# A change to a kernel

A Trainium2 kernel in raw Bass. Each change is traced through the code before it is run; then its result is given, and at the end why.

## The inputs

From the reference program:

~~~python
kernel_name = 'mk_audio_tower_d1_tok_audfeat512_r4_bc9121'
~~~

The reference program's inputs, by name, type and shape:

~~~text
x: float32 [64, 375, 8]
L0_tok_W: float32 [128, 128]
L0_tok_b: float32 [128]
L0_attn_gamma: float32 [128]
L0_attn_beta: float32 [128]
L0_attn_w_qkv: float32 [128, 384]
L0_attn_res_kernel: float32 [8, 1, 33, 1]
L0_attn_w_out: float32 [128, 128]
L0_attn_b_out: float32 [128]
L0_ffn_gate_w: float32 [128, 8]
L0_ffn_gate_b: float32 [8]
L0_ffn_w1: float32 [8, 128, 256]
L0_ffn_b1: float32 [8, 256]
L0_ffn_w2: float32 [8, 256, 128]
L0_ffn_b2: float32 [8, 128]
~~~

## The kernel

This version passes the check below. Parts that the changes do not touch are left out, as marked.

~~~python
import concourse.bass as bass
from concourse import mybir
from contextlib import ExitStack
F32 = mybir.dt.float32
U32 = mybir.dt.uint32
ALU = mybir.AluOpType
ACT = mybir.ActivationFunctionType
AX = mybir.AxisListType
RMAX = bass.bass_isa.ReduceOp.max
B, L, C = 64, 375, 8
PATCH, STRIDE = 16, 8
D = PATCH * C
NP = (L - PATCH) // STRIDE + 1
HEADS, DH = 8, 16
M = D // 2
PAD = -NP % M
KER = 33
ITERS = 6
EXPERTS, HID = 8, 256
EPS = 1e-5
NS = NP + 1
HALF = 64
BB = 8
UN = BB // 2
BLOCKS = B // BB
TT = 120
TILES = BB * NP // TT
TN = NP // TILES
BT = TILES * TT
BTP = BT + 8
GR = 4
SL = 2 * UN
# ... lines 33 to 42 left out
NG = 4
SLOTS = GR * SL
POINTS = 2 * ITERS
LEAD, TRAIL = (0, 1), (2, 3)
STEPS = BLOCKS * EXPERTS
IDLE = ITERS
BEGIN = ITERS
TAIL = BLOCKS * ITERS
LOOPED = TAIL - BEGIN
CN_ME, CN_MO, CN_ROW, CN_COL, CN_EPS, CN_EPS2, CN_IOTA, CN_W = 128, 129, 130, 131, 132, 133, 134, 144
def wait(eng, sem, value):
    if isinstance(value, int) and value <= 0:
        return
    eng.wait_ge(sem, value)
def wait_apart(eng, met, *waits):
    waits = [(s, v if isinstance(v, int) else eng.to_reg(v)) for s, v in waits]
    eng.wait_ge(*met)
    for s, v in waits:
        wait(eng, s, v)
class Steps:
    def __init__(self, eng, sem, per, met):
        self.eng, self.sem, self.per, self.met, self.base, self.k = eng, sem, per, met, 0, 0
    def start(self, block):
        self.base, self.k = block * self.per, 0
    def done(self, ins, apart=False):
        ins.then_inc(self.sem, 1)
        self.k += 1
        if apart:
            wait_apart(self.eng, self.met, (self.sem, self.base + self.k))
        else:
            self.eng.wait_ge(self.sem, self.base + self.k)
    def end(self):
        assert self.k == self.per, self.k
def tower(nc, x, tok_w, tok_b, gamma, beta, w_qkv, res_k, w_out, b_out, gate_w, gate_b, w1, b1, w2, b2,
          consts, scratch, out):
    ctx = ExitStack()
    with ctx:
        def sb(name, shape, dt=F32):
            return ctx.enter_context(nc.sbuf_tensor(name, shape, dt))
        def sem(name):
            return ctx.enter_context(nc.semaphore(name))
        bank = [ctx.enter_context(nc.psum_tensor(f"bank{i}", [128, 512], F32)) for i in range(8)]
        cn = sb("cn", [128, CN_W])
        ident = cn[:, 0:128]
# ... lines 87 to 94 left out
        kpad = sb("kpad", [HEADS, 2 * NP + 1])
        band = sb("band", [128, HEADS, NS])
        bands = sb("bands", [128, HEADS, NS])
        gw_sb = sb("gw_sb", [D, EXPERTS])
        gb_sb = sb("gb_sb", [128, EXPERTS])
        w1_sb = sb("w1_sb", [D, EXPERTS, HID])
        w2_sb = sb("w2_sb", [128, 2 * EXPERTS, D])
        b1_rows = sb("b1_rows", [2 * EXPERTS, 128])
        b1_sb = sb("b1_sb", [128, 2 * EXPERTS])
        b2_sb = sb("b2_sb", [EXPERTS, D])
        resid = sb("resid", [TT, BLOCKS * TILES, D])
# ... lines 106 to 110 left out
        patT = sb("patT", [D, BTP])
# ... lines 112 to 121 left out
        normT = sb("normT", [D, BB, HALF])
        qeo = sb("qeo", [D, BB, 2, NS])
        kT = sb("kT", [D, BB, NS])
        E = [sb(f"E{i}", [128, SL, NS]) for i in range(2)]
        X = [sb(f"X{i}", [128, SL, HALF]) for i in range(2)]
# ... lines 127 to 139 left out
            return [whole[:, CUT[g]:CUT[g + 1], :] for g in range(NG)]
        P, Q, W, T, PF = part("P"), part("Q"), part("W"), part("T"), part("PF")
        gv = sb("gv", [128, SLOTS, DH])
        bv = sb("bv", [128, UN, D])
        O = sb("O", [128, UN, D])
# ... lines 145 to 151 stand in the diff
        topi = sb("topi", [TT, TILES, 8], U32)
        topf = sb("topf", [TT, TILES, 8])
        oh1 = sb("oh1", [TT, TILES, EXPERTS])
        oh2 = sb("oh2", [TT, TILES, EXPERTS])
        dl = sb("dl", [TT, TILES, EXPERTS])
        ex = sb("ex", [TT, TILES, EXPERTS])
# ... lines 158 to 167 stand in the diff
        s_init, s_psum = sem("s_init"), sem("s_psum")
        s_pat, s_pt, s_patT, s_h, s_h0 = sem("s_pat"), sem("s_pt"), sem("s_patT"), sem("s_h"), sem("s_h0")
        s_mv, s_var, s_rstd, s_x1, s_res = sem("s_mv"), sem("s_var"), sem("s_rstd"), sem("s_x1"), sem("s_res")
        s_nm, s_nt, s_normT = sem("s_nm"), sem("s_nt"), sem("s_normT")
        s_q, s_k, s_v, s_qk, s_vals, s_vx = sem("s_q"), sem("s_k"), sem("s_v"), sem("s_qk"), sem("s_vals"), sem("s_vx")
        s_s, s_sub, s_ex, s_norm, s_x = sem("s_s"), sem("s_sub"), sem("s_ex"), sem("s_norm"), sem("s_x")
        s_mx, s_turner = sem("s_mx"), sem("s_turner")
        s_xt, s_xte, s_g, s_gram, s_cs = sem("s_xt"), sem("s_xte"), sem("s_g"), sem("s_gram"), sem("s_cs")
        s_d1, s_d2, s_hb = sem("s_d1"), sem("s_d2"), sem("s_hb")
        s_den, s_den2, s_lamc, s_dd, s_dmax, s_es = (sem("s_den"), sem("s_den2"), sem("s_lamc"), sem("s_dd"),
                                                      sem("s_dmax"), sem("s_es"))
        s_p0 = [sem(f"s_p0{g}") for g in range(NG)]
        s_p = [sem(f"s_p{g}") for g in range(NG)]
        s_pp = [sem(f"s_pp{g}") for g in range(NG)]
        s_w = [sem(f"s_w{g}") for g in range(NG)]
        s_qs = [sem(f"s_qs{g}") for g in range(NG)]
# ... lines 184 to 189 stand in the diff
        s_mv2, s_var2, s_rstd2, s_xn, s_xnt, s_xnT = (sem("s_mv2"), sem("s_var2"), sem("s_rstd2"), sem("s_xn"),
                                                     sem("s_xnt"), sem("s_xnT"))
        s_gt, s_dl, s_exg, s_wt, s_wtt, s_wT, s_b2, s_acc = (sem("s_gt"), sem("s_dl"), sem("s_exg"), sem("s_wt"),
                                                            sem("s_wtt"), sem("s_wT"), sem("s_b2"), sem("s_acc"))
# ... lines 194 to 200 stand in the diff
        def over_blocks(eng, body):
            body(0)
            with eng.Fori(1, BLOCKS - 1) as blk:
                body(blk)
            body(BLOCKS - 1)
        def turned_of(blk):
            return blk - 1 if 0 <= blk - 1 < BLOCKS else None
        def expert_step(i):
# ... lines 209 to 214 stand in the diff
            return (t // POINTS, t % POINTS // 2, t % 2) if 0 <= t < BLOCKS * POINTS else None
        def rows3(ap, blk, n):
            return ap[:, bass.ds(blk * n, n), :]
        @block.sync
        def _(sp):
            def load_patches(blk):
                wait(sp, s_pt, blk)
                for t in range(TILES):
                    src = bass.AP(tensor=x.tensor, offset=blk * (BB * L * C) + t * (TN * STRIDE * C),
                                  ap=[[L * C, BB], [STRIDE * C, TN], [1, D]])
                    sp.dma_start(pat[:, t, :], src).then_inc(s_pat, 16)
            load_patches(0)
            sp.dma_start(kraw[:, :], res_k.rearrange("h a k b -> h (a k b)")).then_inc(s_kraw, 16)
            load_patches(1)
            sp.wait_ge(s_kpad, 2)
            sp.dma_start(scratch[:, :], kpad[:, :]).then_inc(s_scr, 16)
            sp.wait_ge(s_scr, 16)
            for lo, _ in halves:
                src = bass.AP(tensor=scratch.tensor, offset=0, ap=[[1, NS], [2 * NP + 1, HEADS], [1, NS]])
# ... lines 234 to 266 stand in the diff
            def roots(blk):
                wait_apart(pool, (s_cn, 16), (s_mv, blk + 1), (s_nm, blk))
                pool.tensor_scalar(sd[:, 0, :], mv[:, :, 1], EPS, None, ALU.add).then_inc(s_var, 1)
                pool.tensor_scalar(sd[:, 1, :], mv[:, :, 1], 1.0 + EPS, EPS * EPS, ALU.mult, ALU.add).then_inc(s_var, 1)
                pool.wait_ge(s_var, 2 * blk + 2)
                pool.tensor_tensor(out=rstd[:, :, :], in0=sd[:, :, :], in1=half[:, :, :], op=ALU.pow).then_inc(s_rstd, 1)
            def residual(blk):
                wait_apart(pool, (s_cn, 16), (s_h0, blk + 1), (s_rstd, blk + 1))
                for t in range(TILES):
                    ins = pool.tensor_scalar(x1[:, t, :], h0[:, t, :], mv[:, t, 0:1], rstd[:, 0, t:t + 1],
                                             ALU.subtract, ALU.mult)
                ins.then_inc(s_x1, 1)
                pool.tensor_tensor(out=h0b[:, :, :], in0=h0[:, :, :],
                                   in1=bout_sb[0:TT, :].unsqueeze(1).broadcast_to([TT, TILES, D]),
                                   op=ALU.add).then_inc(s_hb, 1)
                pool.wait_ge(s_hb, blk + 1)
                pool.wait_ge(s_x1, blk + 1)
                pool.tensor_tensor(out=rows3(resid, blk, TILES), in0=h0b[:, :, :], in1=x1[:, :, :],
                                   op=ALU.add).then_inc(s_res, 1)
            def values(blk, g):
                i = blk * GR + g
                pool.wait_ge(s_vals, blk + 1)
                wait(pool, s_g, 2 * i - 2)
                src = vals[:, bass.ds(blk * UN, UN), 2 * DH * g:2 * DH * (g + 1)]
                pool.tensor_copy(XT[g % 2][:, :, 0:DH].rearrange("p (u a) d -> p u a d", a=2),
                                 src.rearrange("p u (a d) -> p u a d", a=2)).then_inc(s_vx, 1)
            def scale_rows(blk, g):
                i = blk * GR + g
                pool.wait_ge(s_norm, i + 1)
                wait(pool, s_xt, i - 1)
                pool.tensor_tensor(out=X[g % 2][:, :, 0:NS], in0=E[g % 2][:, :, :],
                                   in1=ri[g % 2][:, :].unsqueeze(2).broadcast_to([128, SL, NS]),
                                   op=ALU.mult).then_inc(s_x, 1)
                pool.tensor_tensor(out=rowsum[:, bass.ds(i * SL, SL)], in0=rs[g % 2][:, :],
                                   in1=ri[g % 2][:, :], op=ALU.mult).then_inc(s_d2, 1)
            def columns(i, b):
                pool.wait_ge(s_xte, i + 1)
                pool.tensor_copy(colsum[:, bass.ds(i * SL, SL)], XT[b][:, :, NY]).then_inc(s_cs, 1)
            pool.wait_ge(s_init, N_INIT)
# ... lines 306 to 310 left out
            pool.dma_start(gb_sb[:, :], gate_b.partition_broadcast(128)).then_inc(s_wc, 16)
            pool.dma_start(w1_sb[:, :, :], w1.rearrange("e h f -> h e f")).then_inc(s_wc, 16)
            pool.dma_start(w2_sb[:, :, :], w2.rearrange("e (c f) h -> f (e c) h", c=2)).then_inc(s_wc, 16)
            pool.dma_start(b1_rows[:, :], b1.rearrange("e (c f) -> (e c) f", c=2)).then_inc(s_wc, 16)
            pool.dma_start(b2_sb[:, :], b2).then_inc(s_wc, 16)
# ... lines 316 to 333 left out
            def next_p(blk, g):
                lo, hi = blk * SLOTS + CUT[g], blk * SLOTS + CUT[g + 1]
                pool.tensor_tensor(out=P[g], in0=gram[:, lo:hi, DH:NY],
                                   in1=lamc[:, 0:1].unsqueeze(2).broadcast_to([128, hi - lo, NS]),
                                   op=ALU.mult).then_inc(s_p0[g], 1)
            def linear_term(blk, k, g):
                n = blk * ITERS + k
                pool.wait_ge(s_qs[g], n + 1)
                pool.wait_ge(s_w[g], n + 1)
                wait(pool, s_p[g], n)
                pool.tensor_tensor(out=T[g], in0=Q[g], in1=W[g], op=ALU.add).then_inc(s_t[g], 1)
            def root2(blk):
                pool.wait_ge(s_mv2, blk + 1)
                wait(pool, s_xn, blk)
                pool.tensor_scalar(sd2, mv2[:, :, 1], EPS, None, ALU.add).then_inc(s_var2, 1)
# ... lines 349 to 351 left out
            for blk in range(BLOCKS + 2):
                for j in range(POINTS):
# ... lines 354 to 357 left out
                    for g in range(NG):
                        step = step_of(blk, j, g)
                        if step and step[1:] == (ITERS - 1, 0) and step[0] + 1 < BLOCKS:
                            next_p(step[0] + 1, g)
                    if j == 4 and turned_of(blk) is not None:
                        root2(turned_of(blk))
        @block.scalar
        def _(act):
            act.dma_start(cn[:, :], consts).then_inc(s_cn, 16)
            act.dma_start(tokw_sb[:, :], tok_w).then_inc(s_wa, 16)
            act.dma_start(tokb_sb[:, :], tok_b.partition_broadcast(128)).then_inc(s_wa, 16)
# ... lines 369 to 371 left out
            act.dma_start(bout_sb[:, :], b_out.partition_broadcast(128)).then_inc(s_wa, 16)
            act.dma_start(wout_sb[:, :], w_out).then_inc(s_wb, 16)
            def patches(blk):
                act.wait_ge(s_pt, blk + 1)
                wait(act, s_h, blk)
                act.activation(patT[:, 0:BT], bank[0][:, 0:BT], ACT.Copy).then_inc(s_patT, 1)
            def normed(blk):
                act.wait_ge(s_nt, blk + 1)
                wait(act, s_v, blk)
                act.activation(normT[:, :, 1:NS].rearrange("p b (t n) -> p b t n", t=TILES),
                               bank[0][:, 0:BT].rearrange("p (t b n) -> p b t n", t=TILES, b=BB),
                               ACT.Identity, bias=bet_sb[:, 0:1], scale=gam_sb[:, 0:1]).then_inc(s_normT, 1)
            def queries_keys(blk):
                q = bank[2][:, 0:BW].rearrange("p (b n) -> p b n", b=BB)
                act.wait_ge(s_q, blk + 1)
                act.activation(qeo[:, :, 0, :], q, ACT.Copy, scale=cn[:, CN_ME:CN_ME + 1]).then_inc(s_qk, 1)
                act.activation(qeo[:, :, 1, :], q, ACT.Copy, scale=cn[:, CN_MO:CN_MO + 1]).then_inc(s_qk, 1)
                act.wait_ge(s_k, blk + 1)
                act.activation(kT[:, :, :], bank[3][:, 0:BW].rearrange("p (b n) -> p b n", b=BB),
                               ACT.Copy).then_inc(s_qk, 1)
            def values(blk):
                act.wait_ge(s_v, blk + 1)
                act.activation(rows3(vals, blk, UN), bank[0][:, :].rearrange("p (u d) -> p u d", u=UN),
                               ACT.Copy).then_inc(s_vals, 1)
            def exps(i, b):
                act.wait_ge(s_sub, i + 1)
                act.activation(E[b][:, :, :], E[b][:, :, :], ACT.Exp).then_inc(s_ex, 1)
            turned = bank[6][:, 0:SL * NZ].rearrange("p (s n) -> p s n", s=SL)
            def xt_out(i, b):
                act.wait_ge(s_xt, i + 1)
                wait(act, s_cs, i - 1)
                wait(act, s_g, 2 * i - 2)
                act.activation(XT[b][:, :, DH:NY + 1], turned, ACT.Copy,
                               scale=cn[:, CN_ROW:CN_ROW + 1]).then_inc(s_xte, 1)
            def gram_out(i):
                act.wait_ge(s_g, 2 * i + 2)
                to = rows3(gram, i, SL).rearrange("p (s a) n -> p s a n", a=2)
                act.activation(to[:, :, 0, :], bank[7][:, 0:SL // 2 * NY].rearrange("p (s n) -> p s n", n=NY),
                               ACT.Copy).then_inc(s_gram, 1)
                for here, there in swaps:
                    act.activation(to[here, :, 1, :], bank[1][there, 0:SL // 2 * NY].rearrange("p (s n) -> p s n", n=NY),
                                   ACT.Copy).then_inc(s_gram, 1)
            act.wait_ge(s_cn, 16)
            act.wait_ge(s_wa, 16 * N_WA)
            act.wait_ge(s_init, N_FIRST)
# ... lines 417 to 442 left out
            body(BLOCKS - 2, ahead=False)
            body(BLOCKS - 1, more=False, ahead=False)
            last = BLOCKS * GR - 1
            gram_out(last - 1)
            xt_out(last, last % 2)
# ... lines 448 to 454 stand in the diff
                    act.activation(P[g], gram[:, CUT[g]:CUT[g + 1], DH:NY], ACT.Copy,
                                   scale=lamc[:, 0:1]).then_inc(s_p0[g], 1)
            def scaled(blk, k, g):
                n = blk * ITERS + k
                if k == 0:
                    act.wait_ge(s_p0[g], blk + 1)
                else:
                    act.wait_ge(s_p[g], n)
                wait(act, s_t[g], n)
                for to, fro in swaps:
                    ins = act.activation(Q[g][to, :, :], P[g][fro, :, :], ACT.Copy, scale=T_IN)
# ... lines 466 to 473 stand in the diff
                act.activation(xnF[:, 0:BT], bank[4][:, 0:BT], ACT.Copy).then_inc(s_xnF, 1)
            def values_out(blk):
                wait(act, s_r, 2 * blk)
                act.activation(gv[:, :, :], gram[:, blk * SLOTS:(blk + 1) * SLOTS, 0:DH], ACT.Copy).then_inc(s_gv, 1)
                act.activation(bv[:, :, :], vals[:, blk * UN:(blk + 1) * UN, :], ACT.Copy).then_inc(s_gv, 1)
            def gate_exp(blk):
                act.wait_ge(s_dl, blk + 1)
                act.activation(ex[:, :, :], dl[:, :, :], ACT.Exp).then_inc(s_exg, 1)
            def attention_rows(blk):
                act.wait_ge(s_ot, blk + 1)
                act.activation(OT[:, 0:BT].rearrange("p (t b n) -> p b t n", t=TILES, b=BB),
# ... lines 485 to 500 stand in the diff
            for g in LEAD:
                scaled(0, 0, g)
            for blk in range(PASSES):
                c = turned_of(blk)
                for j in range(POINTS):
                    if c is not None and j == 6 and blk < BLOCKS:
                        xn_here(c)
                    for n, g in enumerate((0, 2, 1, 3)):
# ... lines 509 to 517 stand in the diff
                        elif j == 6:
                            if blk == BLOCKS:
                                xn_here(c)
                            xn_out(c)
                        elif j == 8:
# ... lines 523 to 530 stand in the diff
                dve.memset(bk[:, :], 0.0).then_inc(s_psum, 1)
            dve.memset(kpad[:, :], 0.0).then_inc(s_kpad, 1)
            dve.wait_ge(s_kraw, 16)
            dve.wait_ge(s_kpad, 1)
            first = NP - KER // 2
            dve.tensor_copy(kpad[:, first:first + KER], kraw[:, :]).then_inc(s_kpad, 1)
# ... lines 537 to 541 left out
            for a, (lo, hi) in enumerate(halves):
                weight = cn[lo:hi, CN_ROW:CN_ROW + 1]
                dve.tensor_scalar(turner[lo:hi, a * NZ:a * NZ + NS], ident[lo:hi, lo:hi], weight, None,
                                  ALU.mult).then_inc(s_turner, 1)
                dve.tensor_tensor(out=turner[lo:hi, a * NZ + NS:a * NZ + NZ], in0=weight, in1=weight,
                                  op=ALU.mult).then_inc(s_turner, 1)
# ... lines 548 to 555 left out
            def ln_apply(dst, src, m, r):
                for t in range(TILES):
                    ins = dve.tensor_scalar(dst[:, t, :], src(t), m[:, t, 0:1], r[:, t:t + 1],
                                            ALU.subtract, ALU.mult)
                return ins
            def embed(blk):
                a1.start(blk)
                dve.wait_ge(s_h, blk + 1)
                wait(dve, s_res, blk)
                dve.tensor_tensor(out=h0[:, :, :],
                                  in0=bank[2][0:TT, 0:TILES * D].rearrange("p (t d) -> p t d", t=TILES),
                                  in1=tokb_sb[0:TT, :].unsqueeze(1).broadcast_to([TT, TILES, D]),
                                  op=ALU.add).then_inc(s_h0, 1)
                dve.wait_ge(s_h0, blk + 1)
                ln_stats(lambda t: h0[:, t, :], stats, mv, a1).then_inc(s_mv, 1)
            def norms(blk):
                dve.wait_ge(s_rstd, blk + 1)
                wait(dve, s_nt, blk)
                ln_apply(nm, lambda t: h0[:, t, :], mv, rstd[:, 1, :]).then_inc(s_nm, 1)
                a1.end()
            def subtract(i, b):
                S = bank[4 + b][:, 0:BW].rearrange("p (s n) -> p s n", s=SL)
                dve.wait_ge(s_s, i + 1)
                dve.reduce_max(mx[b][:, :], S, AX.X).then_inc(s_mx, 1)
                dve.wait_ge(s_mx, i + 1)
                wait(dve, s_x, i - 1)
                dve.tensor_tensor(out=E[b][:, :, :], in0=S,
                                  in1=mx[b][:, :].unsqueeze(2).broadcast_to([128, SL, NS]),
                                  op=ALU.subtract).then_inc(s_sub, 1)
            def normalise(i, b):
                e = E[b]
                a2.start(i)
                dve.wait_ge(s_ex, i + 1)
                wait(dve, s_d2, i - 1)
                a2.done(dve.reduce_sum(r0[:, :], e[:, :, :], AX.X))
                a2.done(dve.scalar_tensor_tensor(out=rs[b][:, :], in0=e[:, :, 0], scalar=float(PAD - 1),
                                                 in1=r0[:, :], op0=ALU.mult, op1=ALU.add))
# ... lines 593 to 612 left out
            dve.reduce_max(cmax[:, :], colsum[:, :], AX.X).then_inc(s_dmax, 1)
            dve.wait_ge(s_d2, BLOCKS * GR)
            dve.reduce_max(den[:, 1:2], rowsum[:, :], AX.X).then_inc(s_den, 1)
            dve.wait_ge(s_dmax, 1)
            dve.tensor_scalar(den[:, 0:1], cmax[:, :], cn[:, CN_COL:CN_COL + 1], None, ALU.mult).then_inc(s_den, 1)
            dve.wait_ge(s_den2, 1)
            dve.tensor_tensor(out=dprod[:, :], in0=den2[:, 0:1], in1=den2[:, 1:2], op=ALU.mult).then_inc(s_dmax, 1)
            dve.wait_ge(s_dmax, 2)
            dve.reciprocal(drec[:, :], dprod[:, :]).then_inc(s_dmax, 1)
# ... lines 622 to 627 stand in the diff
            def squared(g):
                return bank[g][:, 0:(CUT[g + 1] - CUT[g]) * NS].rearrange("p (s n) -> p s n", n=NS)
            def first_half(blk, k, g):
                n = blk * ITERS + k
                dve.wait_ge(s_qs[g], n + 1)
                dve.wait_ge(s_pp[g], n + 1)
                dve.scalar_tensor_tensor(out=W[g], in0=Q[g], scalar=W_IN, in1=squared(g),
                                         op0=ALU.mult, op1=ALU.subtract).then_inc(s_w[g], 1)
            def second_half(blk, k, g):
                n = blk * ITERS + k
                dve.wait_ge(s_t[g], n + 1)
                dve.wait_ge(s_ww[g], n + 1)
                if k == ITERS - 1:
                    wait(dve, s_r, 2 * blk - (g in LEAD))
                dve.scalar_tensor_tensor(out=(P if k < ITERS - 1 else PF)[g], in0=T[g], scalar=T_OUT, in1=squared(g),
                                         op0=ALU.mult, op1=ALU.subtract).then_inc(s_p[g], 1)
            def h1(blk):
                dve.wait_ge(s_pr, blk + 1)
                r = resid[:, blk * TILES:(blk + 1) * TILES, :]
                dve.tensor_tensor(out=r, in0=bank[4][0:TT, 0:TILES * D].rearrange("p (t d) -> p t d", t=TILES),
                                  in1=r, op=ALU.add).then_inc(s_h1, 1)
            c1 = Steps(dve, s_d3, 1, (s_cn, 16))
            c2 = Steps(dve, s_d4, 8, (s_cn, 16))
            def third_stats(blk):
                c1.start(blk)
                r = resid[:, blk * TILES:(blk + 1) * TILES, :]
                dve.wait_ge(s_h1, blk + 1)
                ln_stats(lambda t: r[:, t, :], stats2, mv2, c1).then_inc(s_mv2, 1)
            def third_norm(blk):
                r = resid[:, blk * TILES:(blk + 1) * TILES, :]
                dve.wait_ge(s_rstd2, blk + 1)
                wait(dve, s_xnt, blk)
                ln_apply(xn, lambda t: r[:, t, :], mv2, rstd2).then_inc(s_xn, 1)
                c1.end()
            def every(ap, n):
                return ap.unsqueeze(2).broadcast_to([TT, TILES, n])
            def gate(blk):
                c2.start(blk)
                dve.wait_ge(s_gt, blk + 1)
                c2.done(dve.tensor_tensor(
                    out=lg[:, :, :], in0=bank[4][0:TT, 0:TILES * EXPERTS].rearrange("p (t e) -> p t e", t=TILES),
                    in1=gb_sb[0:TT, :].unsqueeze(1).broadcast_to([TT, TILES, EXPERTS]), op=ALU.add), True)
# ... lines 670 to 672 left out
                dve.tensor_tensor(out=dl[:, :, :], in0=lg[:, :, :], in1=every(top[:, :, 0], EXPERTS),
# ... lines 674 to 677 left out
            def gate_rest(blk):
                c2.done(dve.tensor_copy(topf[:, :, :], topi[:, :, :]))
                places = cn[0:TT, CN_IOTA:CN_IOTA + EXPERTS].unsqueeze(1).broadcast_to([TT, TILES, EXPERTS])
                dve.tensor_tensor(out=oh1[:, :, :], in0=places, in1=every(topf[:, :, 0], EXPERTS), op=ALU.is_equal)
                c2.done(dve.tensor_tensor(out=oh2[:, :, :], in0=places, in1=every(topf[:, :, 1], EXPERTS),
                                          op=ALU.is_equal))
                c2.done(dve.tensor_tensor(out=oh1[:, :, :], in0=oh1[:, :, :], in1=oh2[:, :, :], op=ALU.add))
                dve.wait_ge(s_exg, blk + 1)
                c2.done(dve.tensor_tensor(out=em[:, :, :], in0=ex[:, :, :], in1=oh1[:, :, :], op=ALU.mult))
                dve.reduce_sum(es[:, :], em[:, :, :], AX.X).then_inc(s_es, 1)
                dve.wait_ge(s_es, blk + 1)
# ... lines 689 to 696 stand in the diff
            def attention_out(blk):
                dve.wait_ge(s_r, 2 * blk + 2)
                dve.tensor_scalar(O[:, :, :].rearrange("p u (g x) -> p g u x", g=GR),
                                  bank[4][:, :].rearrange("p (g u x) -> p g u x", g=GR, u=UN),
                                  1.0 / RHO, None, ALU.mult).then_inc(s_o, 1)
            def add_bias(blk):
                dve.wait_ge(s_b2, blk + 1)
                r = resid[:, blk * TILES:(blk + 1) * TILES, :]
# ... lines 705 to 730 stand in the diff
                    for g in (0, 2, 1, 3):
                        step = step_of(blk, j, g)
                        if step:
# ... lines 734 to 740 stand in the diff
                        elif j == 3:
                            h1(c)
                            third_stats(c)
                        elif j == 5:
                            third_norm(c)
                        elif j == 8:
                            gate(c)
                        elif j == 9:
                            gate_rest(c)
# ... lines 750 to 755 stand in the diff
                return pe.matmul(out, lhsT, rhs, start=start, stop=stop, skip_group_check=True)
            met = (s_cn, 16)
            pe.wait_ge(s_psum, 8)
            pe.wait_ge(s_init, N_FIRST)
            pe.wait_ge(s_cn, 16)
            def patches(blk):
                pe.wait_ge(s_pat, 16 * TILES * blk + 16 * TILES)
                wait(pe, s_vals, blk)
                for t in range(TILES):
                    ins = pe.transpose(bank[0][:, t * TT:(t + 1) * TT], pat[:, t, :], ident[0:TT, 0:TT])
                ins.then_inc(s_pt, 1)
            def embed(blk):
                pe.wait_ge(s_patT, blk + 1)
                wait(pe, s_h0, blk)
                for t in range(TILES):
                    ins = mm(bank[2][:, t * D:(t + 1) * D], patT[:, t * TT:t * TT + 128], tokw_sb[:, :])
                ins.then_inc(s_h, 1)
            def normed(blk):
                pe.wait_ge(s_nm, blk + 1)
                for t in range(TILES):
                    ins = pe.transpose(bank[0][:, t * TT:(t + 1) * TT], nm[:, t, :], ident[0:TT, 0:TT])
                ins.then_inc(s_nt, 1)
            def qkv(blk):
                pe.wait_ge(s_normT, blk + 1)
                rhs = normT[:, :, 0:NS]
                mm(bank[2][:, 0:BW].rearrange("p (b n) -> p b n", b=BB), wqkv_sb[:, 0:D], rhs).then_inc(s_q, 1)
                mm(bank[3][:, 0:BW].rearrange("p (b n) -> p b n", b=BB), wqkv_sb[:, D:2 * D], rhs).then_inc(s_k, 1)
                for u in range(UN):
                    ins = mm(bank[0][:, u * D:(u + 1) * D], normT[:, 2 * u:2 * u + 2, :].rearrange("p b n -> p (b n)"),
                             wqkv_sb[:, 2 * D:3 * D])
                ins.then_inc(s_v, 1)
            def scores(blk, g):
# ... lines 788 to 790 left out
                wait(pe, s_sub, i - 1)
                r = slice(32 * g, 32 * g + 32)
                for b in range(BB):
# ... lines 794 to 797 left out
            def turn(i, b):
                pe.wait_ge(s_x, i + 1)
                wait(pe, s_xte, i)
                for u in range(UN):
                    ins = mm(bank[6][:, 2 * u * NZ:2 * (u + 1) * NZ],
                             X[b][:, 2 * u:2 * u + 2, :].rearrange("p b n -> p (b n)"), turner[:, :])
                ins.then_inc(s_xt, 1)
            def pair(out_bank, c, lhsT, rhs, **flags):
                n = rhs.shape[-1]
                for lo, hi in halves:
                    ins = mm(out_bank[lo:hi, c:c + n], lhsT[lo:hi, :], rhs[lo:hi, :], **flags)
                return ins
            def products(i, b):
                wait_apart(pe, met, (s_xte, i + 1), (s_vx, i + 1), (s_gram, 3 * i))
                for s in range(SL):
                    c = slice(s // 2 * NY, s // 2 * NY + NY)
                    for a, (lo, hi) in enumerate(halves):
                        to = halves[1 - a] if s % 2 else halves[a]
                        ins = mm((bank[1] if s % 2 else bank[7])[to[0]:to[1], c], XT[b][lo:hi, s, DH:NY],
# ... lines 817 to 819 left out
            def keep_warm():
                for _ in range(WARM_A):
                    mm(bank[3][:, 0:3 * D], ident, wqkv_sb[:, :])
# ... lines 823 to 856 left out
            last = BLOCKS * GR - 1
            turn(last, last % 2)
            products(last, last % 2)
            pe.wait_ge(s_wc, 16 * N_WC)
            pe.wait_ge(s_wb, 16)
# ... lines 862 to 867 stand in the diff
                    c = slice(s * NS, (s + 1) * NS)
                    for g, t, crossed in first + second:
                        for a, (lo, hi) in enumerate(halves):
                            to = halves[1 - a if crossed else a]
                            last[g] = mm(bank[g][to[0]:to[1], c], t[g][lo:hi, s, :], t[g][lo:hi, s, :])
# ... lines 873 to 876 left out
            def p_ready(i, blk, g):
                wait_apart(pe, met, (s_p[g], i), (s_p0[g], blk + 1))
            def w_ready(n, g):
                wait_apart(pe, met, (s_w[g], n))
# ... lines 881 to 892 left out
            def turn_out(blk):
                wait_apart(pe, met, (s_o, blk + 1))
                for u in range(UN):
                    ins = pe.transpose(bank[4][:, u * 128:(u + 1) * 128], O[:, u, :], ident)
                ins.then_inc(s_ot, 1)
            def project(blk):
                wait_apart(pe, met, (s_OT, blk + 1))
                for t in range(TILES):
                    ins = mm(bank[4][:, t * D:(t + 1) * D], OT[:, t * TT:t * TT + 128], wout_sb[:, :])
                ins.then_inc(s_pr, 1)
            def third_norm(blk):
                wait_apart(pe, met, (s_xn, blk + 1))
                for t in range(TILES):
                    ins = pe.transpose(bank[4][:, t * TT:(t + 1) * TT], xn[:, t, :], ident[0:TT, 0:TT])
                ins.then_inc(s_xnt, 1)
            def gate(blk):
                wait_apart(pe, met, (s_xnF, blk + 1))
                for t in range(TILES):
                    ins = mm(bank[4][:, t * EXPERTS:(t + 1) * EXPERTS], xnF[:, t * TT:t * TT + 128], gw_sb[:, :])
# ... lines 912 to 918 stand in the diff
                        j = g * SL + s
                        pair(bank[4], j * DH, PF[g][:, s, :], gv[:, j, :], start=(j == 0), stop=False)
                    for lo, hi in halves:
                        for a in range(2):
                            h = 2 * g + a
                            dst = bank[4][lo:hi, g * SL * DH:(g + 1) * SL * DH].rearrange("p (u a n) -> p u a n", u=UN, a=2)
                            ins = mm(dst[:, :, a, :], bands[lo:hi, h, :],
# ... lines 926 to 928 left out
            pe.wait_ge(s_init, N_INIT)
            pe.wait_ge(s_vals, BLOCKS)
            pe.wait_ge(s_qk, 3 * BLOCKS)
            pe.wait_ge(s_gram, 3 * BLOCKS * GR)
            def up(q, d, w, *ready):
                wait_apart(pe, met, (s_xnT, d + 1), *ready)
# ... lines 935 to 941 stand in the diff
                d, e = real(q)
                up(q, d + 1, w1_sb[:, e, :])
            def weights(blk):
                wait_apart(pe, met, (s_wtF, blk + 1))
                for t in range(TILES):
                    ins = pe.transpose(bank[4][0:EXPERTS, t * TT:(t + 1) * TT], wtF[:, t, :], ident[0:TT, 0:TT])
                ins.then_inc(s_wtt, 1)
            def second_bias(blk):
                wait_apart(pe, met, (s_wT, blk + 1))
                for t in range(TILES):
                    ins = mm(bank[4][:, t * D:(t + 1) * D], wT[:, t * TT:t * TT + 128], b2_sb[:, :])
# ... lines 953 to 962 stand in the diff
            def down_there(q):
                e = real(q)[1]
                down(q + 1, (q - LOOPED + 1) % 2 if q >= LOOPED else 0, w2_sb[:, 2 * e:2 * e + 2, :])
            def warm():
                for _ in range(WARM_C):
                    mm(bank[5][:, :], ident, w1_sb[:, 0:2, :].rearrange("p e f -> p (e f)"))
# ... lines 969 to 987 left out
            with pe.Fori(1, ITERS) as k:
# ... lines 989 to 992 left out
            with pe.Fori(1, BLOCKS) as blk:
                i = blk * ITERS
# ... lines 995 to 1000 left out
                with pe.Fori(1, ITERS) as k:
                    i = blk * ITERS + k
                    even(i, blk)
                    down_here(i - BEGIN)
                    chosen(blk - 1, k, 0)
# ... lines 1006 to 1011 stand in the diff
                if expert_step(i) is not None:
                    up_there(expert_step(i))
                if c is not None:
                    pieces(c, k, 0)
# ... lines 1016 to 1021 stand in the diff
def shape_constants():
    import numpy as np
    cn = np.zeros((128, CN_W), np.float32)
    cn[:, 0:128] = np.eye(128)
    p = np.arange(128)
# ... lines 1027 to 1032 left out
    cn[:, CN_IOTA:CN_IOTA + EXPERTS] = np.arange(EXPERTS)
    return cn
def kernel(**inputs):
# ... lines 1036 to 1040 left out
    for name in _INS:
        a = _np.ascontiguousarray(inputs[name])
        arrays[f"in_{name}"] = a
        args.append(nc.dram_tensor(f"in_{name}", a.shape, F32, kind="ExternalInput").ap())
    arrays["in_consts"] = shape_constants()
    consts = nc.dram_tensor("in_consts", (128, CN_W), F32, kind="ExternalInput").ap()
    scratch = nc.dram_tensor("scratch", (HEADS, 2 * NP + 1), F32, kind="Internal").ap()
    out = nc.dram_tensor("out", (B, NP, D), F32, kind="ExternalOutput").ap()
# ... lines 1049 to 1051 left out
~~~

## The check

Each version is built for the chip and then run in the instruction-level simulator with its race detector on. The run must end, and the outputs must be finite and agree with the reference within bounds. A version can fail by a data race, a semaphore race, a deadlock, NaN or inf, wrong values, a read of memory that it has not written, or a refusal by the build. The simulator fills memory that was never written with NaN and refuses most reads of bytes that still belong to an earlier tile. The race detector takes semaphore waits and drains, with what follows from them, as order. Queue order serves between TensorE's matmuls and transposes, except in the row-tile case below; on another engine it does not order a compute instruction's write after an earlier compute instruction's read, whatever the distance. It also counts as data races, when nothing orders them, two engines on one PSUM bank and 32-partition quadrant, reads included; two matmuls from different row tiles of one tiling mode into one bank and quadrant; and two Pool instructions in which different Q7 cores both read or both write the same 16 partitions, the cores being counted from each operand's start partition. A wait on an engine's compute instruction covers its earlier compute instructions. Most reads of SBUF or PSUM bytes last written under another tensor's name are refused, padding included.

## Change 1, to the kernel above

~~~diff
--- before.py
+++ after.py
@@ -145,7 +145,7 @@
         OT = sb("OT", [D, BTP])
         xn = nm
         stats2, mv2, sd2, rstd2 = stats, mv, sd[:, 0, :], rstd[:, 0, :]
-        xnT, xnF = sb("xnT", [D, BLOCKS * BT]), sb("xnF", [D, BTP])
+        xnT, xnF = sb("xnT", [D, (BLOCKS + 1) * BT]), sb("xnF", [D, BTP])
         w1c, w2c = sb("w1c", [D, HID]), sb("w2c", [128, 2, D])
         lg = sb("lg", [TT, TILES, EXPERTS])
         top = sb("top", [TT, TILES, 8])
@@ -158,10 +158,12 @@
         em = sb("em", [TT, TILES, EXPERTS])
         es = sb("es", [TT, TILES])
         er = sb("er", [TT, TILES])
-        wt, wtF = sb("wt", [TT, BLOCKS * TILES, EXPERTS]), sb("wtF", [TT, TILES, EXPERTS])
+        wtF = sb("wtF", [TT, TILES, EXPERTS])
+        wrow = nc.dram_tensor("wrow", (BLOCKS, EXPERTS, BT), F32, kind="Internal").ap()
+        wB = [t.rearrange("p a b -> p (a b)")[:, 0:BT] for t in (E[0], E[1], X[0])]
+        bz = sb("bz", [128, 2 * EXPERTS, EXPERTS])
         wT = sb("wT", [EXPERTS, BTP])
         hT = sb("hT", [128, 2, 2, BTP])
-        acc = sb("acc", [TT, TILES, D])
         outb = sb("outb", [TT, TILES, D])
         s_cn, s_wa, s_wb, s_wc = sem("s_cn"), sem("s_wa"), sem("s_wb"), sem("s_wc")
         s_kraw, s_kpad, s_scr, s_band, s_bands = sem("s_kraw"), sem("s_kpad"), sem("s_scr"), sem("s_band"), sem("s_bands")
@@ -184,6 +186,9 @@
         s_t = [sem(f"s_t{g}") for g in range(NG)]
         s_ww = [sem(f"s_ww{g}") for g in range(NG)]
         s_r, s_o = sem("s_r"), sem("s_o")
+        s_wB = [sem(f"s_wB{i}") for i in range(3)]
+        s_wd, s_bz, s_b2p, s_b2r, s_yT, s_fin = (sem("s_wd"), sem("s_bz"), sem("s_b2p"), sem("s_b2r"),
+                                                 sem("s_yT"), sem("s_fin"))
         s_gv, s_xnF, s_wtF, s_wup, s_wdn = sem("s_gv"), sem("s_xnF"), sem("s_wtF"), sem("s_wup"), sem("s_wdn")
         s_ot, s_OT, s_pr, s_h1 = sem("s_ot"), sem("s_OT"), sem("s_pr"), sem("s_h1")
         s_b1t, s_b1 = sem("s_b1t"), sem("s_b1")
@@ -194,7 +199,7 @@
         s_up, s_hT, s_dn, s_mix, s_d3, s_d4, s_out = (sem("s_up"), sem("s_hT"), sem("s_dn"), sem("s_mix"), sem("s_d3"),
                                                sem("s_d4"), sem("s_out"))
         N_WA, N_WC = 6, 6
-        N_FIRST, N_INIT = 4, 10
+        N_FIRST, N_INIT = 4, 11
         halves = [(0, NS), (HALF, HALF + NS)]
         swaps = [(slice(0, HALF), slice(HALF, 128)), (slice(HALF, 128), slice(0, HALF))]
         block = ctx.enter_context(nc.Block())
@@ -209,6 +214,10 @@
             return i - BEGIN if IDLE <= i - BEGIN < IDLE + STEPS else None
         def real(q):
             return (q - IDLE) // EXPERTS, (q - IDLE) % EXPERTS
+        def ends(i):
+            return {54: 0, 56: 1, 58: 2, 60: 3, 62: 4, 64: 5, 72: 6}.get(i)
+        def slot(d):
+            return slice(d * BT, (d + 1) * BT)
         PASSES = (BEGIN + IDLE + STEPS) // ITERS + 1
         def step_of(blk, j, g):
             t = blk * POINTS + j - (g in TRAIL)
@@ -234,33 +243,39 @@
                 sp.dma_start(band[lo:lo + NS, :, :], src).then_inc(s_band, 16)
             with sp.Fori(2, BLOCKS) as blk:
                 load_patches(blk)
-            def store(blk):
-                sp.wait_ge(s_mix, IDLE + 2 + 8 * blk + 8)
-                for t in range(TILES):
-                    dst = bass.AP(tensor=out.tensor, offset=blk * (BB * NP * D) + t * (TN * D),
-                                  ap=[[NP * D, BB], [D, TN], [1, D]])
-                    sp.dma_start(dst, outb[:, t, :]).then_inc(s_out, 16)
             def up_weights(q):
                 wait(sp, s_up, 2 * q)
                 sp.dma_start(w1c[:, :], w1[real(q)[1], :, :]).then_inc(s_wup, 16)
             def down_weights(q):
                 wait(sp, s_dn, q + 1)
                 sp.dma_start(w2c[:, :, :], w2[real(q)[1], :, :].rearrange("(c f) h -> f c h", c=2)).then_inc(s_wdn, 16)
+            def weight_rows(d):
+                sp.wait_ge(s_wT, d + 1)
+                sp.dma_start(wrow[d, :, :], wT[:, 0:BT]).then_inc(s_wd, 16)
+            def row_over(q):
+                d, e = real(q)
+                sp.wait_ge(s_wd, 16 * d + 16)
+                if q - IDLE >= 3:
+                    sp.wait_ge(s_hT, 2 * (q - 3) + 4)
+                sp.dma_start(wB[q % 3], wrow[d, e, :].partition_broadcast(128)).then_inc(s_wB[q % 3], 16)
             sp.dma_start(w2c[:, :, :], w2[real(-1)[1], :, :].rearrange("(c f) h -> f c h", c=2)).then_inc(s_wdn, 16)
-            for q in range(LOOPED):
-                up_weights(q)
+            for q in range(IDLE + STEPS):
+                if q < LOOPED:
+                    up_weights(q)
                 if q < LOOPED - 1:
                     down_weights(q)
-                if q - IDLE > EXPERTS and real(q)[1] == 1:
-                    store(real(q)[0] - 1)
-            for blk in range(real(LOOPED - 2)[0], BLOCKS):
-                store(blk)
+                if q % ITERS == 0 and 0 < q // ITERS <= BLOCKS:
+                    weight_rows(q // ITERS - 1)
+                if q == IDLE:
+                    row_over(q)
+                if IDLE <= q and q + 1 < IDLE + STEPS:
+                    row_over(q + 1)
             sp.wait_ge(s_out, 16 * TILES * BLOCKS)
         @block.gpsimd
         def _(pool):
             for t in (normT[:, :, :], patT[:, BT:BTP], X[0][:, :, :], X[1][:, :, :]):
                 pool.memset(t, 0.0).then_inc(s_init, 1)
-            for t in (OT[:, BT:BTP], wT[:, BT:BTP], hT[:, 0, :, :], hT[:, 1, :, BT:BTP], xnF[:, BT:BTP]):
+            for t in (OT[:, BT:BTP], wT[:, BT:BTP], hT[:, 0, :, :], hT[:, 1, :, BT:BTP], xnF[:, BT:BTP], bz[:, :, :]):
                 pool.memset(t, 0.0).then_inc(s_init, 1)
             pool.memset(half[:, :, :], -0.5).then_inc(s_init, 1)
             pool.memset(xnT[:, 0:BT], 0.0).then_inc(s_xnT, 1)
@@ -448,7 +463,9 @@
             gram_out(last)
             act.wait_ge(s_init, N_INIT)
             act.wait_ge(s_b1t, 1)
-            act.activation(b1_sb[:, :], bank[6][:, 0:2 * EXPERTS], ACT.Copy).then_inc(s_b1, 1)
+            act.activation(b1_sb[:, :], bank[6][:, 0:2 * EXPERTS], ACT.Copy, scale=-1.0).then_inc(s_b1, 1)
+            for e in range(EXPERTS):
+                act.activation(bz[:, 2 * e:2 * e + 2, e], bank[6][:, 2 * e:2 * e + 2], ACT.Copy).then_inc(s_bz, 1)
             act.wait_ge(s_lamc, 1)
             def first_p():
                 for g in range(NG):
@@ -466,8 +483,7 @@
                 ins.then_inc(s_qs[g], 1)
             def xn_out(blk):
                 act.wait_ge(s_xnF, blk + 1)
-                to = (blk + 1) % BLOCKS
-                act.activation(xnT[:, to * BT:(to + 1) * BT], xnF[:, 0:BT], ACT.Copy).then_inc(s_xnT, 1)
+                act.activation(xnT[:, slot(blk + 1)], xnF[:, 0:BT], ACT.Copy).then_inc(s_xnT, 1)
             def xn_here(blk):
                 act.wait_ge(s_xnt, blk + 1)
                 wait(act, s_gt, blk)
@@ -485,16 +501,15 @@
                                bank[4][:, :].rearrange("p (b n) -> p b n", b=BB)[:, :, 1:NS].rearrange(
                                    "p b (t n) -> p b t n", t=TILES),
                                ACT.Copy).then_inc(s_OT, 1)
-            def relus(q):
-                e = real(q)[1]
-                b = (q - LOOPED + 1) % 2 if q >= LOOPED else 0
-                for f in range(2):
-                    act.wait_ge(s_up, 2 * q + f + 1)
-                    act.wait_ge(s_dn, q if q > LOOPED else q + 1)
-                    act.activation(hT[:, b, f, 0:BT], bank[5 + f][:, 0:BT], ACT.Relu,
-                                   bias=b1_sb[:, 2 * e + f:2 * e + f + 1]).then_inc(s_hT, 1)
+            def store(d):
+                act.wait_ge(s_fin, d + 1)
+                for t in range(TILES):
+                    dst = bass.AP(tensor=out.tensor, offset=d * (BB * NP * D) + t * (TN * D),
+                                  ap=[[NP * D, BB], [D, TN], [1, D]])
+                    act.dma_start(dst, outb[:, t, :]).then_inc(s_out, 16)
             def turned_weights(blk):
                 act.wait_ge(s_wtt, blk + 1)
+                wait(act, s_wd, 16 * blk)
                 act.activation(wT[:, 0:BT], bank[4][0:EXPERTS, 0:BT], ACT.Copy).then_inc(s_wT, 1)
             act.activation(outb[:, 0, 0:1], cn[0:TT, 0:1], ACT.Copy).then_inc(s_hT, 2 * IDLE + 2)
             first_p()
@@ -509,9 +524,6 @@
                         step = step_of(blk, j + 1, g)
                         if step and step[2] == 0:
                             scaled(step[0], step[1], g)
-                        i = blk * ITERS + j // 2
-                        if n == 1 and expert_step(i) is not None and j % 2 == (i < TAIL):
-                            relus(expert_step(i))
                     if c is not None:
                         if j == 2:
                             attention_rows(c)
@@ -523,8 +535,11 @@
                             gate_exp(c)
                         elif j == 10:
                             turned_weights(c)
+                    if j % 2 and ends(blk * ITERS + j // 2) is not None:
+                        store(ends(blk * ITERS + j // 2))
                     if blk < BLOCKS and j == 9:
                         values_out(blk)
+            store(BLOCKS - 1)
         @block.vector
         def _(dve):
             for bk in bank:
@@ -622,6 +637,8 @@
             dve.wait_ge(s_dmax, 3)
             dve.tensor_scalar(lamc[:, :], drec[:, :], RHO, None, ALU.mult).then_inc(s_lamc, 1)
             dve.memset(top[:, :, :], 0.0).then_inc(s_mix, IDLE + 2)
+            dve.wait_ge(s_b2p, 1)
+            dve.tensor_tensor(out=b2_sb[:, :], in0=bank[4][0:EXPERTS, 0:D], in1=b2_sb[:, :], op=ALU.add).then_inc(s_b2r, 1)
             dve.wait_ge(s_band, 16 * 2)
             for lo, hi in halves:
                 dve.tensor_scalar(bands[lo:hi, :, :], band[lo:hi, :, ::-1], RHO, None, ALU.mult).then_inc(s_bands, 1)
@@ -689,8 +706,6 @@
                 c2.done(dve.reciprocal(er[:, :], es[:, :]))
                 c2.end()
             def gate_weights(blk):
-                dve.tensor_tensor(out=wt[:, blk * TILES:(blk + 1) * TILES, :], in0=em[:, :, :],
-                                  in1=every(er[:, :], EXPERTS), op=ALU.mult).then_inc(s_wt, 1)
                 wait(dve, s_wtt, blk)
                 dve.tensor_tensor(out=wtF[:, :, :], in0=em[:, :, :], in1=every(er[:, :], EXPERTS),
                                   op=ALU.mult).then_inc(s_wtF, 1)
@@ -705,26 +720,32 @@
                 dve.wait_ge(s_h1, blk + 1)
                 dve.tensor_tensor(out=r, in0=bank[4][0:TT, 0:TILES * D].rearrange("p (t d) -> p t d", t=TILES),
                                   in1=r, op=ALU.add).then_inc(s_acc, 1)
-            def mix(q):
-                blk, e = real(q)
+            def weighted(q):
+                e = real(q)[1]
+                b = (q - LOOPED + 1) % 2 if q >= LOOPED else 0
+                dve.wait_ge(s_b1, 1)
+                dve.wait_ge(s_wB[q % 3], 16 * ((q - IDLE) // 3) + 16)
+                for f in range(2):
+                    dve.wait_ge(s_up, 2 * q + f + 1)
+                    dve.wait_ge(s_dn, q if q > LOOPED else q + 1)
+                    dve.scalar_tensor_tensor(out=hT[:, b, f, 0:BT], in0=bank[5 + f][:, 0:BT],
+                                             scalar=b1_sb[:, 2 * e + f:2 * e + f + 1], in1=wB[q % 3],
+                                             op0=ALU.max, op1=ALU.mult).then_inc(s_hT, 1)
+            def add_up(q):
+                d, e = real(q)
                 dve.wait_ge(s_dn, q + 2)
-                before = acc
-                if e == 0:
-                    dve.wait_ge(s_wt, blk + 1)
-                    dve.wait_ge(s_acc, blk + 1)
+                y = xnT[:, slot(d)]
+                if e:
                     dve.wait_ge(s_mix, q + 2)
-                    before = resid[:, blk * TILES:(blk + 1) * TILES, :]
+                    dve.tensor_tensor(out=y, in0=bank[7][:, 0:BT], in1=y, op=ALU.add).then_inc(s_mix, 1)
                 else:
-                    dve.wait_ge(s_mix, q + 2)
-                dst = acc
-                if e == EXPERTS - 1:
-                    dst = outb
-                    wait(dve, s_out, 16 * TILES * blk)
-                y = bank[7][0:TT, 0:TILES * D].rearrange("p (t d) -> p t d", t=TILES)
-                for t in range(TILES):
-                    ins = dve.scalar_tensor_tensor(out=dst[:, t, :], in0=y[:, t, :], scalar=wt[:, blk * TILES + t, e:e + 1],
-                                                   in1=before[:, t, :], op0=ALU.mult, op1=ALU.add)
-                ins.then_inc(s_mix, 1)
+                    dve.tensor_copy(y, bank[7][:, 0:BT]).then_inc(s_mix, 1)
+            def finish(d):
+                dve.wait_ge(s_yT, d + 1)
+                wait(dve, s_out, 16 * TILES * d)
+                dve.wait_ge(s_acc, d + 1)
+                dve.tensor_tensor(out=outb[:, :, :], in0=bank[d % 2][0:TT, 0:TILES * D].rearrange("p (t d) -> p t d", t=TILES),
+                                  in1=resid[:, d * TILES:(d + 1) * TILES, :], op=ALU.add).then_inc(s_fin, 1)
             for blk in range(PASSES):
                 c = turned_of(blk)
                 for j in range(POINTS):
@@ -734,7 +755,11 @@
                             (second_half if step[2] else first_half)(step[0], step[1], g)
                     i = blk * ITERS + j // 2
                     if expert_step(i - 1) is not None and j % 2 == (i >= TAIL):
-                        mix(expert_step(i - 1))
+                        add_up(expert_step(i - 1))
+                    if expert_step(i) is not None and j % 2 == (i < TAIL):
+                        weighted(expert_step(i))
+                    if j % 2 and ends(i) is not None:
+                        finish(ends(i))
                     if c is not None:
                         if j == 1:
                             attention_out(c)
@@ -750,6 +775,7 @@
                             gate_weights(c)
                         elif j == 11:
                             add_bias(c)
+            finish(BLOCKS - 1)
         @block.tensor
         def _(pe):
             def mm(out, lhsT, rhs, start=True, stop=True):
@@ -862,6 +888,10 @@
             pe.transpose(bank[6][:, 0:2 * EXPERTS], b1_rows[:, :], ident[0:16, 0:16]).then_inc(s_b1t, 1)
             for _ in range(WARM_B):
                 mm(bank[5][:, :], ident, w1_sb[:, 0:2, :].rearrange("p e f -> p (e f)"))
+            pe.wait_ge(s_bz, EXPERTS)
+            for n in range(2 * EXPERTS):
+                ins = mm(bank[4][0:EXPERTS, 0:D], bz[:, n, :], w2_sb[:, n, :], start=(n == 0), stop=(n == 2 * EXPERTS - 1))
+            ins.then_inc(s_b2p, 1)
             def squares(first, second):
                 last = {}
                 for s in range(SL):
@@ -912,7 +942,7 @@
                 ins.then_inc(s_gt, 1)
             def results(blk, part):
                 if part == 0:
-                    wait_apart(pe, met, (s_acc, blk), (s_gv, 2 * blk + 2))
+                    wait_apart(pe, met, (s_acc, blk), (s_gv, 2 * blk + 2), (s_b2r, 1))
                 for g in (LEAD, TRAIL)[part]:
                     wait_apart(pe, met, (s_p[g], ITERS * blk + ITERS))
                     for s in range(SL):
@@ -935,7 +965,7 @@
                 for f in range(2):
                     wait_apart(pe, met, (s_hT, 2 * q + f + 1))
                     mm(bank[5 + f][:, 0:BT], w[:, f * 128:(f + 1) * 128],
-                       xnT[:, bass.ds(d % BLOCKS * BT, BT)]).then_inc(s_up, 1)
+                       xnT[:, bass.ds(d * BT, BT)]).then_inc(s_up, 1)
             def up_here(q):
                 up(q, (q + EXPERTS - IDLE) >> 3, w1c, (s_wup, 16 * q + 16))
             def up_there(q):
@@ -953,10 +983,8 @@
                 ins.then_inc(s_b2, 1)
             def down(p, b, w, *ready):
                 wait_apart(pe, met, (s_hT, 2 * p + 2), (s_mix, p + 1), *ready)
-                for t in range(TILES):
-                    for f in range(2):
-                        ins = mm(bank[7][:, t * D:(t + 1) * D], hT[:, b, f, t * TT:t * TT + 128],
-                                 w[:, f, :], start=(f == 0), stop=(f == 1))
+                for f in range(2):
+                    ins = mm(bank[7][:, 0:BT], w[:, f, :], hT[:, b, f, 0:BT], start=(f == 0), stop=(f == 1))
                 ins.then_inc(s_dn, 1)
             def down_here(p):
                 down(p, 0, w2c, (s_wdn, 16 * p + 16))
@@ -1006,6 +1034,12 @@
                     odd(i, blk)
                     up_here(i - BEGIN)
                     chosen(blk - 1, k, 1)
+            def turn_back(d):
+                wait_apart(pe, met, (s_mix, IDLE + 2 + 8 * d + 8), (s_p[d % 2], BLOCKS * ITERS))
+                wait(pe, s_fin, d - 1)
+                for t in range(TILES):
+                    ins = pe.transpose(bank[d % 2][0:TT, t * D:(t + 1) * D], xnT[:, d * BT + t * TT:d * BT + (t + 1) * TT], ident)
+                ins.then_inc(s_yT, 1)
             even(BLOCKS * ITERS, BLOCKS, lead=False)
             for i in range(TAIL, BEGIN + IDLE + STEPS + 1):
                 c, k = turned_of(i // ITERS), i % ITERS
@@ -1016,6 +1050,9 @@
                 down_there(expert_step(i - 1))
                 if c is not None:
                     pieces(c, k, 1)
+                if ends(i) is not None:
+                    turn_back(ends(i))
+            turn_back(BLOCKS - 1)
 _INS = ['x', 'L0_tok_W', 'L0_tok_b', 'L0_attn_gamma', 'L0_attn_beta', 'L0_attn_w_qkv', 'L0_attn_res_kernel',
         'L0_attn_w_out', 'L0_attn_b_out', 'L0_ffn_gate_w', 'L0_ffn_gate_b', 'L0_ffn_w1', 'L0_ffn_b1',
         'L0_ffn_w2', 'L0_ffn_b2']
~~~

### Trace

1. Hunks in order.
 - xnT grows from 8 to 9 slots of 360 columns.
 - wt and acc go. Added are DRAM wrow, wB over E[0], E[1] and X[0], and bz.
 - Nine semaphores are added, and N_INIT goes 10→11. New helpers are `ends` and `slot`.
 - SP: `store` leaves; `weight_rows` and `row_over` enter.
 - Pool: one more memset, bz.
 - ACT: negated b1_sb, eight bz writes, xn_out by slot, relus removed, store added, a wait on s_wd.
 - DVE: b2_sb correction through bank 4; `weighted`, `add_up` and `finish` replace `mix`.
 - PE: bz matmuls into bank 4, s_b2r in `results`, transposed `down`, `turn_back` into banks 0/1.

2. Constants: NP=45, NS=46, TILES=3, BT=360, TAIL=48, LOOPED=42, PASSES=13. Bytes per partition: xnT +1440, bz +512, wt −768, acc −1536, net −352. Space does not grow. E[i] has 8·46=368 columns and X[0] 512, so `[:, 0:BT]` fits each.

3. N_INIT: Pool increments s_init by 4, then 6, then 1, which is 11. ACT waits for `N_INIT` before it writes bz over the memset. Does the formula hold? relu(x+b)·w = max(x,−b)·w + b·w. The first term is `op0=ALU.max, op1=ALU.mult` with b1_sb negated. The second needs row e of b2 to gain Σ b1·w2. `bz[:, 2e:2e+2, e]` puts b1 in column e only, and 16 matmuls accumulate over n into bank4[0:8, 0:128]. It matches.

4. Bank 4 at that moment: its last DVE reader is subtract. PE has passed turn(31), which waits on s_x=32, behind s_norm=32, behind DVE's subtracts. DVE reads after s_b2p. PE's next write of bank 4 is results(0,0), with `(s_b2r, 1)`. b2_sb's DMA is behind PE's s_wc wait, hence behind s_b2p. PE's s_bz wait also keeps up(0) off bank 6 until ACT has read it. No cycle: PE needs ACT's bz, ACT needs PE's s_b1t, and DVE needs PE.

5. s_hT now has two incrementing engines: ACT adds 14, DVE then two per step. Can DVE's come first? weighted(6) waits s_up≥13, and up(6) waits s_hT≥13, which only ACT's 14 can meet. Ordered. After weighted(q) the count is 2q+4. down(p) asks for 2p+2, exactly weighted(p−1), and up(q) for 2q+f+1, so bank 5+f was read. hT buffers: for q≤42 the wait is s_dn≥q+1, step q−1 consumed; later, with two buffers, s_dn≥q, step q−2 consumed.

6. wB: row_over(6) goes to E[0], 7 to E[1], 8 to X[0], 9 to E[0] again after s_hT≥16, which is weighted(6) complete. s_wB slot counts are 16, 32 and so on, and weighted waits `16*((q-IDLE)//3)+16`. One DMA per slot is in flight. Old accesses to E and X[0]: the first row_over is behind s_wd, s_wT, s_wtt. These follow ACT's exps, DVE's wait for all s_d2 (covering Pool's reads), and PE's turns. The names written stay E and X.

7. wrow: weight_rows(d) follows s_wT=d+1; row_over waits 16d+16, so the DRAM read follows the write. turned_weights(d) waits s_wd≥16d before overwriting wT, which also keeps s_wd's increments apart.

8. Could SP stall in a cycle? weight_rows(d) stands at q=6(d+1), after that q's weight loads. wT(0) comes at pass 1, j=10, i=11; weighted(6) at i=12, j=1 of pass 2. For d=6, SP stands at q=42 until i=47; row_over(42) was issued already and row_over(43) serves i=49. For d=7, q=48 waits for i=53, and row_over(49) serves i=55. Each precedes its use.

9. DVE now holds what ACT did at the same points. For i<48: even j is add_up(i−7), behind PE's down_here; odd j is weighted(i−6), behind up_here, placed before chosen(...,1). At i=48, j=0, weighted(42) waits s_dn≥43, which is down(42). PE first runs pieces(7,0,0). If that is results' lead part, its inputs came at pass 7; the trail halves run at j=0 before weighted. down(42) needs s_mix≥43, add_up(40) at i=47. The bodies of pieces and chosen are left out; the DVE points j=1,3,5,8,9,11 agree with a part order that does not wait behind weighted.

10. xnT: y of block d goes to slot d, whose last reader is up(8d+5). add_up(8d+6) waits s_dn≥8d+8, later in PE order, so the overwrite is ordered. For d=0 it is the zero slot, read by the idle steps only. The last slot is 8: columns 2880 to 3240, exactly the width. Later experts wait s_mix≥q+2 before reading y.

11. down: w[:, f, :] is [128,128], hT [128,360], out bank7[:,0:360], one bank, start at f=0. s_mix≥p+1 means add_up(p−2) has read bank 7. turn_back transposes 120 columns to [120,128], three per bank.

12. Are banks 0/1 free for turn_back? s_p[0] or s_p[1]≥48 is the last DVE read of the squares; `wait(pe, s_fin, d - 1)` gives finish(d−2) before reuse, so d=2 needs finish(0). s_mix for d is 8d+16, reached at i=8d+20: d=4 at 52 (ends 62), d=5 at 60 (ends 64), d=6 at 68 (ends 72), d=7 at 76, handled after the loop. finish waits s_yT, s_acc and s_out=48d. ACT's store follows s_fin, and SP ends at 384, all 24 DMAs.

13. Removed wt write: em and er are still read by wtF. The next block's overwrites are behind PE gate(blk+1), which follows weights(blk) and its s_wtF wait. The waits lost with relus guarded hT and banks 5 and 6, and weighted carries them. Operands: weighted and add_up have one PSUM tensor input each, and the outputs are SBUF fp32. The Trainium skill allows at most one PSUM tensor input to a VectorE instruction. `t.rearrange` is called on E[i] itself rather than a slice; the printed notation admits it, but it stays a small build risk.

14. Forecast: no fault follows from the printed lines. The riskiest access is the row broadcast into E and X[0] against weighted's reads, closed by `sp.wait_ge(s_hT, 2 * (q - 3) + 4)`; what remains open is the omitted pieces order and the rearrange call. A pass is expected.

Verdict before the run: it passes the check (chance of passing: 80 in 100).

### Result

The version passed the check. It also gave the right result on a Trainium2 chip.

## Why change 1 passed

A near version failed with a semaphore race:

~~~text
SemaphoreRace: DVE (I-3513) waits for semaphore $182 s_wB >= 16, which can be met by SP (I-119) (incremented it to 16) and also by SP (I-121) (incremented it to 32): on hardware the wait may pass after either.
~~~

From that version to this one:

~~~diff
--- before.py
+++ after.py
@@ -187,6 +187,7 @@
         s_ww = [sem(f"s_ww{g}") for g in range(NG)]
         s_r, s_o = sem("s_r"), sem("s_o")
-        s_wd, s_wB, s_bz, s_b2p, s_b2r, s_yT, s_fin = (sem("s_wd"), sem("s_wB"), sem("s_bz"), sem("s_b2p"), sem("s_b2r"),
-                                                       sem("s_yT"), sem("s_fin"))
+        s_wB = [sem(f"s_wB{i}") for i in range(3)]
+        s_wd, s_bz, s_b2p, s_b2r, s_yT, s_fin = (sem("s_wd"), sem("s_bz"), sem("s_b2p"), sem("s_b2r"),
+                                                 sem("s_yT"), sem("s_fin"))
         s_gv, s_xnF, s_wtF, s_wup, s_wdn = sem("s_gv"), sem("s_xnF"), sem("s_wtF"), sem("s_wup"), sem("s_wdn")
         s_ot, s_OT, s_pr, s_h1 = sem("s_ot"), sem("s_OT"), sem("s_pr"), sem("s_h1")
@@ -257,5 +258,5 @@
                 if q - IDLE >= 3:
                     sp.wait_ge(s_hT, 2 * (q - 3) + 4)
-                sp.dma_start(wB[q % 3], wrow[d, e, :].partition_broadcast(128)).then_inc(s_wB, 16)
+                sp.dma_start(wB[q % 3], wrow[d, e, :].partition_broadcast(128)).then_inc(s_wB[q % 3], 16)
             sp.dma_start(w2c[:, :, :], w2[real(-1)[1], :, :].rearrange("(c f) h -> f c h", c=2)).then_inc(s_wdn, 16)
             for q in range(IDLE + STEPS):
@@ -724,5 +725,5 @@
                 b = (q - LOOPED + 1) % 2 if q >= LOOPED else 0
                 dve.wait_ge(s_b1, 1)
-                dve.wait_ge(s_wB, 16 * (q - IDLE) + 16)
+                dve.wait_ge(s_wB[q % 3], 16 * ((q - IDLE) // 3) + 16)
                 for f in range(2):
                     dve.wait_ge(s_up, 2 * q + f + 1)
~~~

The tightest place is the row broadcast. At `if q == IDLE:` SP issues `row_over(6)` and then at once `row_over(7)`, with no wait for the first row's DMA. In the near version both raised one `s_wB`, and `weighted(6)` waited `16 * (q - IDLE) + 16`, which is 16. The message names that wait and two SP increments that can meet it. They are these two broadcasts: only `row_over` raises `s_wB`, and its first two calls bring it to 16 and 32.

The Trainium skill's DMA page states the rule. A DMA's 16 comes as separate increments from engines that finish independently. With two DMAs in flight on one semaphore, the later one's early increments can fill the earlier one's count, so DVE could read a wB row that has not fully landed.

Now `s_wB[q % 3]` gives rows 6, 7 and 8 a semaphore each. Row 9 returns to `s_wB[0]` only after `sp.wait_ge(s_hT, 2 * (q - 3) + 4)`, that is 16, which `weighted(6)` reaches after its own wait on `s_wB[0]` for 16. Each semaphore so has one DMA in flight, and `16 * ((q - IDLE) // 3) + 16` has a single meaning. The same wait keeps row 9 from overwriting E[0] while `weighted(6)` reads it.

The trace in hindsight. The forecast was right. Step 6 decided it: slot counts of 16 and 32, "One DMA per slot is in flight", and reuse of slot 0 behind s_hT≥16. Step 6 did not ask what one shared semaphore would have done, which is the near version's fault. Step 9 leaned on the left-out bodies of `pieces` and `chosen` for the order around `weighted(42)`. Step 13 left open whether `t.rearrange` on E and X is accepted. The pass settles both: the build took the call and the run ended.

To carry over. When a change streams DMAs through several slots, check for every semaphore whose waits count one DMA at a time that its next DMA is issued only after some wait, on any engine, has seen the previous full 16; guarding the slot's bytes alone does not make a shared count safe.
